# A change to a kernel

A Trainium2 kernel in raw Bass. Each change is traced through the code before it is run; then its result is given, and at the end why.

## The inputs

From the reference program:

~~~python
kernel_name = 'mk_adj_preln_d1_adj_r2_a1190a'
_drawn_inputs = setup_inputs
def setup_inputs(seed: int=0):
    np.random.seed(seed)
    _w = jnp.asarray
    def _rec_inputs():
        import jax
        import jax.numpy as jnp
        _gk = jax.random.key(seed)
        x = -0.0005207 + 1.001 * jax.random.normal(jax.random.fold_in(_gk, 1), (4096, 128), jnp.float32)
        _a = jax.random.bernoulli(jax.random.fold_in(_gk, 2), 0.00195312, (4096, 4096))
        _a = jnp.logical_or(_a, jnp.eye(4096, dtype=bool))
        _af = _a.astype(jnp.float32)
        _af = _af * jax.random.uniform(jax.random.fold_in(_gk, 3), (4096, 4096), jnp.float32, 0.05, 1)
        adj = _af
        return (x, adj)
    x, adj = _rec_inputs()
    def _L0_gnn_setup():
        import jax, jax.numpy as jnp
        import numpy as np
        D_IN = 128
        D_ATTN = 64
        STEPS = 2
        TOP_P = 0.9
        TAU = 1.0
        LN_EPS = 1e-05
        N_NODES = 4096
        def _top_p_attention(X, W1, W2, W3):
            q = X @ W1.T @ W2.T
            k = X @ W3.T
            logits = q @ k.T / TAU
            probs = jax.nn.softmax(logits, axis=-1)
            idx = jnp.argsort(-probs, axis=-1)
            sp = jnp.take_along_axis(probs, idx, axis=-1)
            cs = jnp.cumsum(sp, axis=-1)
            keep_sorted = cs - sp < TOP_P
            rows = jnp.arange(probs.shape[0])[:, None]
            mask = jnp.zeros(probs.shape, dtype=bool).at[rows, idx].set(keep_sorted)
            A = probs * mask
            return A / jnp.maximum(A.sum(-1, keepdims=True), 1e-12)
        key = jax.random.key(seed)
        ks = jax.random.split(key, 8)
        N, d, da, steps = (N_NODES, D_IN, D_ATTN, STEPS)
        X = jax.random.normal(ks[0], (N, d), dtype=jnp.float32)
        S = jax.random.uniform(ks[1], (N, N), dtype=jnp.float32)
        W1 = jax.random.normal(ks[2], (da, d), dtype=jnp.float32) / np.sqrt(d)
        W2 = jax.random.normal(ks[3], (da, da), dtype=jnp.float32) / np.sqrt(da)
        W3 = jax.random.normal(ks[4], (da, d), dtype=jnp.float32) / np.sqrt(d)
        U1 = jax.random.normal(ks[5], (steps, d, d), dtype=jnp.float32) / np.sqrt(d)
        U2 = jax.random.normal(ks[6], (steps, d, d), dtype=jnp.float32) / np.sqrt(d)
        ln_g = jnp.ones((d,), dtype=jnp.float32)
        ln_b = jnp.zeros((d,), dtype=jnp.float32)
        return {'X': X, 'S': S, 'W1': W1, 'W2': W2, 'W3': W3, 'U1': U1, 'U2': U2, 'ln_g': ln_g, 'ln_b': ln_b}
    _L0_gnn_all = _L0_gnn_setup()
    _L0_gnn_in = {k: v for k, v in _L0_gnn_all.items() if k in ('W1', 'W2', 'W3', 'U1', 'U2', 'ln_g', 'ln_b')}
    del _L0_gnn_all
    return {'x': x, 'adj': adj, 'L0_gnn_W1': _L0_gnn_in['W1'], 'L0_gnn_W2': _L0_gnn_in['W2'], 'L0_gnn_W3': _L0_gnn_in['W3'], 'L0_gnn_U1': _L0_gnn_in['U1'], 'L0_gnn_U2': _L0_gnn_in['U2'], 'L0_gnn_ln_g': _L0_gnn_in['ln_g'], 'L0_gnn_ln_b': _L0_gnn_in['ln_b']}
def setup_inputs(seed=0):
    import zlib
    import numpy as np
    out = dict(_drawn_inputs(seed))
    spreads = {'L0_gnn_ln_g': (1.0, 0.2), 'L0_gnn_ln_b': (0.0, 0.1)}
    factors = {}
    for name, (base, spread) in spreads.items():
        noise = np.random.default_rng([zlib.crc32(name.encode()), seed]).standard_normal(out[name].shape)
        drawn = base * np.exp(spread * noise) if base else spread * noise
        out[name] = jnp.asarray(drawn.astype(out[name].dtype))
    for name, factor in factors.items():
        out[name] = (out[name] * factor).astype(out[name].dtype)
    return out
~~~

## The kernel

This version passes the check below. Parts that the changes do not touch are left out, as marked.

~~~python
import math
from contextlib import ExitStack
import concourse.bass as bass
from concourse import mybir
F32 = mybir.dt.float32
BF16 = mybir.dt.bfloat16
I32 = mybir.dt.int32
U8 = mybir.dt.uint8
ALU = mybir.AluOpType
ACT = mybir.ActivationFunctionType
AX = mybir.AxisListType
P = 128
STEPS = 2
TOP_P = 0.9
LN_EPS = 1e-5
BANK = 512
# ... lines 17 to 26 left out
AHEAD_AGAIN = 14.0
SHRINK = 80.0
FEW = 30.0
LOWEST = -60.0
# ... lines 31 to 39 stand in the diff
    PAIRS = NT // 2
    CHUNK = 2 * BANK
    BUFS = 4
    NC = N // CHUNK
    NB = N // BANK
    JC = 4
# ... lines 46 to 54 stand in the diff
        def sb(name, shape, dt=F32):
            return ctx.enter_context(nc.sbuf_tensor(name, shape, dt))
        def sem(name):
            return ctx.enter_context(nc.semaphore(name))
        ps_logits = ctx.enter_context(nc.psum_tensor("ps_logits", [P, 2, CHUNK], F32))
        ps_turn = ctx.enter_context(nc.psum_tensor("ps_turn", [P, 2, BANK], F32))
        ps_att = ctx.enter_context(nc.psum_tensor("ps_att", [P, BANK], F32))
        ps_adj = ctx.enter_context(nc.psum_tensor("ps_adj", [P, BANK], F32))
        xa = sb("xa", [P, NT, D])
        xf = sb("xf", [P, NT, D])
        bufs = sb("bufs", [P, BUFS, N])
        probs_t = sb("probs_t", [P, NT, 2 * P])
        q_ab = sb("q_ab", [P, N], BF16)
        q_ac = sb("q_ac", [P, N], BF16)
# ... lines 69 to 74 stand in the diff
        fin = sb("fin", [P, 2, 2, 2 * D])
        z_base = fin[:, 0, :, D:2 * D]
        z_pair = sb("z_pair", [P, 2, D])
        eye_sb = sb("eye_sb", [P, P])
        root = sb("root", [P, 1])
        wq2 = sb("wq2", [D, 2, DA])
        wk2 = sb("wk2", [D, 2, DA])
        u_eye = sb("u_eye", [D, 2, 2 * D])
        u_last = sb("u_last", [D, 2, D])
# ... lines 84 to 88 left out
        stat = sb("stat", [P, 6, NT])
# ... lines 90 to 92 left out
        gram_half = sb("gram_half", [P, DA])
        key_gram = sb("key_gram", [DA, DA], BF16)
        key_parts = sb("key_parts", [P, NB + 1])
# ... lines 96 to 100 left out
        below = sb("below", [P, N])
        unused = sb("unused", [P, N], U8)
        q_spread = below[0:DA, 0:N // 2].bitcast(BF16)
        w1_sb = below[0:DA, 0:D]
        w2t_sb = below[0:DA, D:D + DA]
        MOST = NT - 2
        z_most = bufs[:, 0, 0:MOST * D].rearrange("p (t d) -> p t d", d=D)
        adj_rows = xf[:].rearrange("p t d -> p (t d)")
        squares = bufs[:, 1, :].rearrange("p (t d) -> p t d", d=D)
        gain = q_ab[:, 0:2 * D].bitcast(F32)
        shift = q_ab[:, 2 * D:4 * D].bitcast(F32)
# ... lines 112 to 126 left out
        row_sum = sb("row_sum", [P, NT])
        minus_one = sb("minus_one", [P, 1])
        minus_half = sb("minus_half", [P, 1])
        def build_tile(tile, tiles=2):
# ... lines 131 to 142 stand in the diff
        xt_ready = sem("xt_ready")
        xt_copied = sem("xt_copied")
# ... lines 145 to 154 stand in the diff
        exp_ready = sem("exp_ready")
        masked = sem("masked")
        kept_ready = sem("kept_ready")
        gram_ready = sem("gram_ready")
# ... lines 159 to 188 left out
        xa_most_loaded = sem("xa_most_loaded")
        xa_last_loaded = sem("xa_last_loaded")
        xf_most_loaded = sem("xf_most_loaded")
        xf_last_loaded = sem("xf_last_loaded")
        dve_seq = sem("dve_seq")
        pool_seq = sem("pool_seq")
        final_loaded = sem("final_loaded")
# ... lines 196 to 199 left out
        norm_parts = ((z_most, MOST, slice(0, MOST)), (z_pair[:], NT - MOST, slice(MOST, NT)))
        block = ctx.enter_context(nc.Block())
        def fill_of_turn(step, t):
            return FILLS * step + NB * t + 2 * max(0, (t - 1) // 2)
        def fill_of_finish(step, p):
            return fill_of_turn(step, min(2 * p + 2, NT - 1)) + NB
# ... lines 206 to 209 left out
        def passes(step, t):
            return PASSES[0] * t if step == 0 else PASSES[0] * NT + PASSES[1] * t
        STORES = 3
        def stored_before(step, p):
# ... lines 214 to 238 stand in the diff
                if step == 0:
                    sp.dma_start(rows(xa_dram, p), fin[:, 0, :, D:2 * D]).then_inc(stored, 16)
                    sp.dma_start(rows(xf_dram, p), fin[:, 1, :, D:2 * D]).then_inc(stored, 16)
            def load_base(p):
                if p > 0:
                    sp.wait_ge(z_ready, PAIRS + p)
                sp.dma_start(z_base, rows(z_dram, p)).then_inc(z_base_loaded, 16)
            for step in range(STEPS):
# ... lines 247 to 254 left out
                    if step == 1:
                        load_base(p)
                if step == 0:
# ... lines 258 to 293 stand in the diff
                        pe.wait_ge(turn_free, FILLS)
# ... lines 295 to 304 stand in the diff
                product(NB * step + NB - 1)
            def gram_of_keys(step):
                pe.wait_ge(gram_copied, step + 1)
                pe.matmul(ps_adj[:, 0:DA], gram[:], wk2[:, 0, :], start=True, stop=True).then_inc(half_ready, 1)
                pe.wait_ge(half_copied, step + 1)
                pe.matmul(ps_adj[0:DA, DA:2 * DA], wk2[:, 0, :], gram_half[:], start=True, stop=True)\
                    .then_inc(key_gram_ready, 1)
            def moments_of(step):
# ... lines 313 to 318 stand in the diff
                              start=True, stop=True).then_inc(spread_ready, 1)
                pe.wait_ge(key_sum_ready, step + 1)
                for t in range(NT):
                    pe.matmul(ps_turn[:, 0, 2 * t:2 * t + 2], q_ab[:, bass.ts(t, P)], key_sum[:], start=True, stop=True)
                pe.wait_ge(spread_used, NB * (step + 1))
                for t in range(NT):
                    mm = pe.matmul(ps_turn[:, 0, 2 * NT + t:2 * NT + t + 1], q_spread[:, bass.ts(t, P)], ones_half[0:DA, :],
                                   start=True, stop=True)
                mm.then_inc(moments_ready, 1)
            def turn_x(step, g):
                n = NB * step + g
                if n >= 2:
                    pe.wait_ge(xt_copied, n - 1)
                for j in range(BANK // P):
                    mm = pe.transpose(ps_turn[:, g % 2, j * P:(j + 1) * P], xa[:, 4 * g + j, :], eye_sb[:])
                mm.then_inc(xt_ready, 1)
            def product(n):
                pe.wait_ge(xt_copied, n + 1)
                if n >= 2:
                    pe.wait_ge(part1_sub, 2 * (n - 1))
                for w, weight in enumerate((wq2, wk2)):
                    mm = pe.matmul(ps_logits[:, n % 2, w * BANK:(w + 1) * BANK], weight[:].rearrange("p a b -> p (a b)"),
                                   x_t[n % 2], start=True, stop=True)
                mm.then_inc(qk_ready, 1)
            def logits_of(step, t, chunks=range(NC)):
                for c in chunks:
                    n = NC * NT * step + NC * t + c
                    if n >= 2:
                        pe.wait_ge(logits_taken, n - 1)
                    for b in range(2):
                        dst = ps_logits[:, c % 2, b * BANK:(b + 1) * BANK]
                        cols = slice((2 * c + b) * BANK, (2 * c + b + 1) * BANK)
                        for m, (q, k) in enumerate(((q_ab, k_ab), (q_ab, k_ba), (q_ac, k_ca))):
                            mm = pe.matmul(dst, q[:, bass.ts(t, P)], k[:, cols], start=(m == 0), stop=(m == 2))
                    mm.then_inc(logits_ready, 1)
            def turn(step, t):
# ... lines 355 to 357 left out
                for f in range(NB):
                    if base + f >= 2:
                        pe.wait_ge(turn_free, base + f - 1)
                    for j in range(BANK // P):
                        blk = BANK // P * f + j
                        mm = pe.transpose(ps_turn[:, f % 2, j * P:(j + 1) * P], bufs[:, buf, blk * P:(blk + 1) * P],
                                          eye_sb[:])
                    mm.then_inc(turn_full, 1)
            def att_product(step, p, tiles):
                if 0 in tiles:
                    pe.wait_ge(turn_free, fill_of_turn(step, 2 * p + 1) + NB)
                    if PAIRS * step + p > 0:
                        pe.wait_ge(att_copied, PAIRS * step + p)
                for j in tiles:
                    mm = pe.matmul(ps_att[:, 0:2 * P], xa[:, j, :], probs_t[:, j, :], start=(j == 0), stop=(j == NT - 1))
                if NT - 1 in tiles:
                    mm.then_inc(att_done, 1)
            def adj_product(step, p, chunks):
                n = PAIRS * step + p
                xf_in = xa if step == 0 else xf
                for c in chunks:
# ... lines 379 to 381 left out
                    for j in range(JC):
                        mm = pe.matmul(ps_adj[:, 0:2 * P], xf_in[:, JC * c + j, :], adj_buf[:, c % AB, j, :],
# ... lines 384 to 387 left out
                for tile in range(2):
                    mm = pe.matmul(ps_adj[:, tile * P:(tile + 1) * P], xf_in[:, 2 * p + tile, :], eye_sb[:], start=False,
                                   stop=(tile == 1), skip_group_check=True)
                mm.then_inc(adj_done, 1)
            def finish(step, p):
# ... lines 393 to 395 left out
                for b, (src, ready) in enumerate(((att_t, att_copied), (adj_out_t, adj_copied))):
                    pe.wait_ge(ready, n + 1)
                    pe.wait_ge(turn_free, base + b - 1)
                    for tile in range(2):
                        mm = pe.matmul(ps_turn[:, b, tile * 2 * D:tile * 2 * D + width], src[:, tile * P:(tile + 1) * P],
                                       (u_eye if step == 0 else u_last)[:, b, :], start=True, stop=True)
                    mm.then_inc(turn_full, 1)
# ... lines 403 to 415 stand in the diff
                    pe.wait_ge(xf_last_loaded, 16)
                for t in range(NT + 1):
                    p, odd = t // 2, t % 2
# ... lines 419 to 421 left out
                    if ahead:
                        logits_of(step, t + 3, range(0, 2))
# ... lines 424 to 427 left out
                    if ahead:
                        logits_of(step, t + 3, range(2, NC))
# ... lines 430 to 437 left out
        def _(act):
            def load_rows(t):
                if t > 0:
                    act.wait_ge(rows_summed, t)
                act.dma_start(adj_rows, adj[t * P:(t + 1) * P, :]).then_inc(rows_loaded, 16)
# ... lines 443 to 479 stand in the diff
                    act.wait_ge(qk_ready, n - 1)
                act.activation(x_t[n % 2], ps_turn[:, n % 2, :], ACT.Copy).then_inc(xt_copied, 1)
            def copy_grams(step):
                act.wait_ge(gram_ready, step + 1)
                act.activation(gram[:], ps_att[:, 0:D], ACT.Copy).then_inc(gram_copied, 1)
                act.wait_ge(half_ready, step + 1)
                act.activation(gram_half[:], ps_adj[:, 0:DA], ACT.Copy).then_inc(half_copied, 1)
                act.wait_ge(key_gram_ready, step + 1)
                act.activation(key_gram[:], ps_adj[0:DA, DA:2 * DA], ACT.Copy).then_inc(key_gram_copied, 1)
            def exp_of(step, t):
                n, buf = NT * step + t, t % BUFS
                act.wait_ge(max_ready, n + 1)
                for half in range(2):
                    cols = slice(half * (N // 2), (half + 1) * (N // 2))
                    act.activation(bufs[:, buf, cols], bufs[:, buf, cols], ACT.Exp, bias=neg_max[:, buf:buf + 1],
                                   accum_out=half_mass[:, buf, half:half + 1]).then_inc(exp_ready, 1)
            def evaluate(step, t):
# ... lines 497 to 503 left out
                act.activation(unused[:], bufs[:, buf, :], ACT.Relu, scale=-1.0, bias=point[:, buf, 0:1],
                               accum_out=raw[:, buf, 0:1]).then_inc(eval_ready, 1)
# ... lines 506 to 508 left out
                act.activation(unused[:], bufs[:, buf, :], ACT.Sign, scale=-1.0, bias=point[:, buf, 0:1],
                               accum_out=raw[:, buf, 1:2]).then_inc(eval_ready, 1)
            def count_again(step, t):
# ... lines 512 to 514 left out
                act.activation(unused[:], bufs[:, buf, :], ACT.Sign, scale=-1.0, bias=point[:, buf, 3:4],
                               accum_out=raw[:, buf, 2:3]).then_inc(eval_ready, 1)
            def take_turned(step, t):
                base, par = fill_of_turn(step, t), t % 2
                for f in range(NB):
                    act.wait_ge(turn_full, base + f + 1)
                    act.activation(probs_t[:, 4 * f:4 * f + 4, par * P:(par + 1) * P],
                                   ps_turn[:, f % 2, :].rearrange("p (j i) -> p j i", i=P),
                                   ACT.Copy).then_inc(turn_free, 1)
            def copy_adj(step, p):
# ... lines 525 to 528 left out
                act.activation(adj_out_t[:], ps_adj[:, 0:2 * P], ACT.Copy).then_inc(adj_copied, 1)
            def copy_att(step, p):
                n = PAIRS * step + p
                act.wait_ge(att_done, n + 1)
                act.activation(att_t[:], ps_att[:, 0:2 * P], ACT.Copy).then_inc(att_copied, 1)
            def take_finished(step, p, b):
# ... lines 535 to 545 left out
                for tile in range(2):
                    last = act.activation(fin[:, b, tile, 0:width], ps_turn[:, b, tile * 2 * D:tile * 2 * D + width],
                                          ACT.Copy, scale=inv[:, bass.ds(2 * p + tile, 1)])
                    last.then_inc(fin_ready, 1)
                act.drain().then_inc(turn_free, 1)
            def square(half):
                act.wait_ge(final_stat, 4 * half + 1)
                z, _, tiles = norm_parts[half]
                act.activation(squares[:, tiles, :], z, ACT.Square).then_inc(final_stat, 1)
            def root(half):
                act.wait_ge(final_stat, 4 * half + 3)
                tiles = norm_parts[half][2]
# ... lines 558 to 570 stand in the diff
                    count_again(step, 0)
                    evaluate(step, 1)
                for t in range(NT):
                    p, odd = t // 2, t % 2
                    if t > 0:
                        if step == 0:
                            load_rows(t)
# ... lines 578 to 584 left out
                    if t + 2 < NT:
                        exp_of(step, t + 2)
# ... lines 587 to 606 left out
        def _(pool):
# ... lines 608 to 612 left out
            def add_z(step, p):
# ... lines 614 to 619 left out
                if step == 0:
                    pool.tensor_tensor(z_pair[:], z_pair[:], xa[:, bass.ts(p, 2), :], ALU.add).then_inc(z_ready, 1)
# ... lines 622 to 625 left out
            def link(ins):
                links[0] += 1
                ins.then_inc(pool_seq, 1)
                pool.wait_ge(pool_seq, links[0])
            def beside(ins):
                links[0] += 1
                ins.then_inc(pool_seq, 1)
# ... lines 633 to 666 left out
            def first_guess(step, t):
# ... lines 668 to 671 left out
                of = slice(t, t + 1)
# ... lines 673 to 690 left out
                link(pool.tensor_scalar(minus_log_n, qi, qi, base[:, of], mul, sub))
                link(pool.tensor_scalar(minus_log_n, minus_log_n, 0.0, None, low))
                pool.sem_inc(density_ready, 1)
            def next_guess(step, t):
# ... lines 695 to 704 left out
                beside(pool.tensor_scalar(few, found, N - FEW, 2.0, ALU.is_gt, mul))
                link(pool.tensor_scalar(found, found, (AHEAD if step == 0 else 0.0) - N / 2.0, 8.0 * N, add, low))
# ... lines 707 to 730 left out
            def last_guess(step, t):
# ... lines 732 to 743 left out
                link(pool.tensor_scalar(move, move, count, 1.0, mul, low))
                link(pool.tensor_scalar(move, move, -0.8, None, high))
                link(pool.tensor_scalar(grown, move, tilt, 1.0, mul, add))
# ... lines 747 to 763 stand in the diff
                first_guess(step, 1)
                if step == 1:
                    last_guess(step, 0)
# ... lines 767 to 782 left out
            pool.wait_ge(final_loaded, 64)
            pool.tensor_tensor(xf[:], xf[:], shift.unsqueeze(1).to_broadcast([P, NT, D]), ALU.add).then_inc(shifted, 1)
        @block.vector
        def _(dve):
            chain = [0]
            def link(ins):
                chain[0] += 1
                ins.then_inc(dve_seq, 1)
                dve.wait_ge(dve_seq, chain[0])
# ... lines 792 to 838 stand in the diff
                    .then_inc(key_sum_ready, 1)
            def spread_moments(step):
                for g in range(NB):
                    n = NB * step + g
                    cols = slice(g * BANK, (g + 1) * BANK)
                    dve.wait_ge(spread_ready, n + 1)
                    dve.tensor_tensor(q_spread[:, cols], (ps_att, ps_adj)[g % 2][0:DA, :], q_ab[0:DA, cols], ALU.mult)\
                        .then_inc(spread_used, 1)
            def take(step, t, c):
                n, buf = NT * step + t, t % BUFS
                dve.wait_ge(logits_ready, NC * n + c + 1)
                if c == 0 and n >= BUFS:
                    last = n - BUFS
                    dve.wait_ge(turn_full, fill_of_turn(last // NT, last % NT) + NB)
                if c == 0 and n > 0:
                    dve.wait_ge(max_ready, n)
                dve.tensor_scalar(bufs[:, buf, c * CHUNK:(c + 1) * CHUNK], ps_logits[:, c % 2, :], 1.0, None,
                                  ALU.mult, ALU.max, accum_out=chunk_max[:, c:c + 1]).then_inc(logits_taken, 1)
            def maximum(step, t):
                n, buf = NT * step + t, t % BUFS
                dve.wait_ge(logits_taken, NC * n + NC)
                dve.tensor_reduce(neg_max[:, buf:buf + 1], chunk_max[:], AX.X, ALU.max, negate=True)\
                    .then_inc(max_ready, 1)
            assert NC == 4
            mul, add, sub, is_lt, is_le, is_ge, is_gt = (ALU.mult, ALU.add, ALU.subtract, ALU.is_lt, ALU.is_le,
# ... lines 864 to 869 left out
            def all_bad(other=lambda: None):
                link(dve.transpose(bad_t[:], bad[:]))
                link(dve.tensor_reduce(bad_any[:, 0:1], bad_t[:], AX.X, ALU.max))
# ... lines 873 to 877 left out
                dve.tensor_reduce(bad_any[0:1, 5:6], bad_any[0:1, 0:4], AX.X, ALU.max).then_inc(dve_seq, 1)
# ... lines 879 to 881 left out
            def window_cut(e, par, between=lambda: None):
                total, top = mass_of[:, par:par + 1], top_of[:, par:par + 1]
                link(dve.scalar_tensor_tensor(out=below[:], in0=e, scalar=top, in1=e, op0=is_le, op1=mul, accum_out=tail))
                link(dve.tensor_scalar(lack, total, TOP_P - 1.0, tail, mul, add))
                width = N // PIECES
# ... lines 887 to 909 left out
                link(dve.scalar_tensor_tensor(out=flags[:], in0=left, scalar=none, in1=right, op0=add, op1=is_ge,
                                              accum_out=bad[:, 0:1]))
# ... lines 912 to 936 left out
            def general_cut(e, par):
# ... lines 938 to 940 left out
                with dve.Fori(0, BISECTIONS) as _i:
                    restart()
                    link(dve.tensor_scalar(mid, low, high, 0.5, add, mul))
                    link(dve.scalar_tensor_tensor(out=below[:], in0=e, scalar=mid, in1=e, op0=is_gt, op1=mul,
                                                  accum_out=mass))
# ... lines 946 to 962 left out
            def search(step, t):
                par = t % BUFS
                e = bufs[:, par, :]
# ... lines 966 to 1003 left out
                dve.scalar_tensor_tensor(out=e, in0=e, scalar=cut_test, in1=e, op0=is_ge, op1=mul,
                                         accum_out=kept[:, t:t + 1]).then_inc(masked, 1)
                if t % 2:
                    pair = slice(t - 1, t + 1)
                    dve.wait_ge(masked, NT * step + t + 1)
                    link(dve.tensor_scalar(kept[:, pair], kept[:, pair], 1e-12, None, ALU.max))
                    dve.reciprocal(kept_inv[:, pair], kept[:, pair]).then_inc(kept_ready, 1)
            def invert_rows(p):
                dve.wait_ge(rows_summed, 2 * p + 2)
                link(dve.tensor_scalar(row_tmp[:], row_sum[:, bass.ts(p, 2)], 1.0, None, ALU.add))
# ... lines 1014 to 1025 stand in the diff
                    invert_rows(PAIRS - 1)
            restart()
            for half, (z, n, tiles) in enumerate(norm_parts):
                def over_rows(v):
                    return v.unsqueeze(2).to_broadcast([P, n, D])
                if half == 0:
                    dve.wait_ge(final_loaded, 64)
                else:
                    dve.wait_ge(z_ready, STEPS * PAIRS)
                link(dve.tensor_reduce(stat[:, 0, tiles], z, AX.X, ALU.add))
                link(dve.tensor_scalar(stat[:, 1, tiles], stat[:, 0, tiles], 1.0 / D, None, ALU.mult))
                dve.tensor_tensor(z, z, over_rows(stat[:, 1, tiles]), ALU.subtract).then_inc(final_stat, 1)
                dve.wait_ge(final_stat, 4 * half + 2)
                link(dve.tensor_reduce(stat[:, 0, tiles], squares[:, tiles, :], AX.X, ALU.add))
                dve.tensor_scalar(stat[:, 2, tiles], stat[:, 0, tiles], 1.0 / D, LN_EPS, ALU.mult, ALU.add)\
                    .then_inc(final_stat, 1)
                link(dve.tensor_tensor(z, z, gain.unsqueeze(1).to_broadcast([P, n, D]), ALU.mult))
                dve.wait_ge(final_stat, 4 * half + 4)
                link(dve.reciprocal(stat[:, 4, tiles], stat[:, 3, tiles]))
                link(dve.tensor_tensor(z, z, over_rows(stat[:, 4, tiles]), ALU.mult))
                if half == 0:
                    dve.wait_ge(shifted, 1)
                dve.tensor_tensor(xf[:, tiles, :], xf[:, tiles, :], z, ALU.add).then_inc(final_ready, 1)
def kernel(x, adj, L0_gnn_W1, L0_gnn_W2, L0_gnn_W3, L0_gnn_U1, L0_gnn_U2, L0_gnn_ln_g, L0_gnn_ln_b):
    import numpy as np
# ... lines 1051 to 1060 stand in the diff
        "u1_t": np.ascontiguousarray(np.asarray(L0_gnn_U1).transpose(0, 2, 1)),
        "u2_t": np.ascontiguousarray(np.asarray(L0_gnn_U2).transpose(0, 2, 1)),
        "ln_g": np.ascontiguousarray(L0_gnn_ln_g),
        "ln_b": np.ascontiguousarray(L0_gnn_ln_b),
# ... lines 1065 to 1071 stand in the diff
~~~

## The check

Each version is built for the chip and then run in the instruction-level simulator with its race detector on. The run must end, and the outputs must be finite and agree with the reference within bounds. A version can fail by a data race, a semaphore race, a deadlock, NaN or inf, wrong values, a read of memory that it has not written, or a refusal by the build. The simulator fills memory that was never written with NaN and refuses most reads of bytes that still belong to an earlier tile. The race detector takes semaphore waits and drains, with what follows from them, as order. Queue order serves between TensorE's matmuls and transposes, except in the row-tile case below; on another engine it does not order a compute instruction's write after an earlier compute instruction's read, whatever the distance. It also counts as data races, when nothing orders them, two engines on one PSUM bank and 32-partition quadrant, reads included; two matmuls from different row tiles of one tiling mode into one bank and quadrant; and two Pool instructions in which different Q7 cores both read or both write the same 16 partitions, the cores being counted from each operand's start partition. A wait on an engine's compute instruction covers its earlier compute instructions. Most reads of SBUF or PSUM bytes last written under another tensor's name are refused, padding included.

## Change 1, to the kernel above

~~~diff
--- before.py
+++ after.py
@@ -31,9 +31,9 @@
 PIECES = 16
 ROUNDS = 5
 def program(nc, x, adj, adj_t, w1, w2_t, w3_t, u1_t, u2_t, ln_g, ln_b, eye, out):
-    N, D = x.shape
+    _, NT, D = x.shape
+    N = NT * P
     DA = w1.shape[0]
-    NT = N // P
     LN2 = math.log(2.0)
     LOG_SCALE, LOG_SHIFT = LN2 * 2.0 ** -23, (0.043 - 127) * LN2
     LOG_NODES = math.log(N / math.sqrt(2 * math.pi))
@@ -46,9 +46,9 @@
     AB = 4
     AC = NT // JC
     FILLS = NT * NB + 2 * PAIRS
-    xa_dram = nc.dram_tensor("xa_next", [N, D], F32, kind="Internal").ap()
-    xf_dram = nc.dram_tensor("xf_next", [N, D], F32, kind="Internal").ap()
-    z_dram = nc.dram_tensor("z_sum", [N, D], F32, kind="Internal").ap()
+    xa_dram = nc.dram_tensor("xa_next", [P, NT, D], F32, kind="Internal").ap()
+    xf_dram = nc.dram_tensor("xf_next", [P, NT, D], F32, kind="Internal").ap()
+    z_dram = nc.dram_tensor("z_sum", [P, NT, D], F32, kind="Internal").ap()
     def tiled(ap):
         return ap.rearrange("(t p) d -> p t d", p=P)
     with ExitStack() as ctx:
@@ -69,6 +69,7 @@
         k_ab = sb("k_ab", [P, N], BF16)
         k_ba = sb("k_ba", [P, N], BF16)
         k_ca = sb("k_ca", [P, N], BF16)
+        warm = sb("warm", [P, 1])
         adj_buf = sb("adj_buf", [P, AB, JC, 2 * P])
         att_t = sb("att_t", [P, 2 * P])
         adj_out_t = sb("adj_out_t", [P, 2 * P])
@@ -131,12 +132,17 @@
             return probs_t[:, tile:tile + tiles, :].rearrange("p a b -> p (a b)")
         x_t = [build_tile(2 * i) for i in range(2)]
         rest = [[build_tile(4 + 4 * i + 2 * w) for w in range(2)] for i in range(2)]
-        part = [[[build_tile(12 + 6 * i + 3 * w + m, 1).bitcast(BF16) for m in range(3)] for w in range(2)]
-                for i in range(2)]
-        loaded_x = sem("loaded_x")
+        G = BANK // P
+        lo, hi = slice(0, DA), slice(DA, 2 * DA)
+        first = (q_ac, k_ca)
+        loaded_x = [sem(f"loaded_x{g}") for g in range(NB)]
         loaded_w = sem("loaded_w")
+        loaded_u = sem("loaded_u")
+        centred = sem("centred")
+        squared = sem("squared")
+        var_ready = sem("var_ready")
+        rooted = sem("rooted")
         normed = sem("normed")
-        squared = sem("squared")
         consts = sem("consts")
         wq_ready = sem("wq_ready")
         w_ready = sem("w_ready")
@@ -145,10 +151,9 @@
         qk_ready = sem("qk_ready")
         part1_ready = sem("part1_ready")
         part1_sub = sem("part1_sub")
-        qk_split = sem("qk_split")
+        part2_ready = sem("part2_ready")
         part3_ready = sem("part3_ready")
-        k_ba_placed = sem("k_ba_placed")
-        k_ca_placed = sem("k_ca_placed")
+        placed = sem("placed")
         logits_ready = sem("logits_ready")
         logits_taken = sem("logits_taken")
         max_ready = sem("max_ready")
@@ -214,25 +219,21 @@
             return 16 * (STORES * p if step == 0 else STORES * PAIRS + p)
         @block.sync
         def _(sp):
-            sp.dma_start(xa[:], tiled(x)).then_inc(loaded_x, 16)
-            sp.dma_start(eye_sb[:], eye).then_inc(loaded_w, 16)
-            sp.dma_start(w1_sb, w1).then_inc(loaded_w, 16)
-            sp.dma_start(w2t_sb, w2_t).then_inc(loaded_w, 16)
-            for half in range(2):
-                sp.dma_start(wk2[:, half, :], w3_t).then_inc(loaded_w, 16)
+            for g in range(NB):
+                sp.dma_start(xa[:, bass.ts(g, G), :], x[:, bass.ts(g, G), :]).then_inc(loaded_x[g], 16)
             for b, u_t in enumerate((u2_t, u1_t)):
-                sp.dma_start(u_eye[:, b, 0:D], u_t[0]).then_inc(loaded_w, 16)
-                sp.dma_start(u_eye[:, b, D:2 * D], eye).then_inc(loaded_w, 16)
-                sp.dma_start(u_last[:, b, :], u_t[1]).then_inc(loaded_w, 16)
+                sp.dma_start(u_eye[:, b, 0:D], u_t[0]).then_inc(loaded_u, 16)
+                sp.dma_start(u_eye[:, b, D:2 * D], eye).then_inc(loaded_u, 16)
+                sp.dma_start(u_last[:, b, :], u_t[1]).then_inc(loaded_u, 16)
             def load_adj(step, p, chunks):
                 n = AC * (PAIRS * step + p)
                 for c in chunks:
-                    src = adj_t[c * JC * P:(c + 1) * JC * P, bass.ts(p, 2 * P)].rearrange("(j q) i -> q j i", q=P)
+                    src = adj_t[p, :, bass.ts(c, JC), :]
                     if n + c >= AB:
                         sp.wait_ge(adj_used, n - AB + c + 1)
                     sp.dma_start(adj_buf[:, c % AB], src).then_inc(adj_loaded[c % AB], 16)
             def rows(ap, p):
-                return tiled(ap)[:, bass.ts(p, 2), :]
+                return ap[:, bass.ts(p, 2), :]
             def store(step, p):
                 sp.wait_ge(z_ready, PAIRS * step + p + 1)
                 sp.dma_start(rows(z_dram, p), z_pair[:]).then_inc(stored, 16)
@@ -258,36 +259,37 @@
                     load_adj(1, 0, range(AB))
                     sp.wait_ge(stored, stored_before(0, PAIRS - 1))
                     sp.wait_ge(rows_summed, NT)
-                    sp.dma_start(xf[:, 0:MOST, :], tiled(xf_dram)[:, 0:MOST, :]).then_inc(xf_most_loaded, 16)
+                    sp.dma_start(xf[:, 0:MOST, :], xf_dram[:, 0:MOST, :]).then_inc(xf_most_loaded, 16)
                     sp.wait_ge(att_done, PAIRS)
-                    sp.dma_start(xa[:, 0:MOST, :], tiled(xa_dram)[:, 0:MOST, :]).then_inc(xa_most_loaded, 16)
+                    sp.dma_start(xa[:, 0:MOST, :], xa_dram[:, 0:MOST, :]).then_inc(xa_most_loaded, 16)
                     store(0, PAIRS - 1)
                     sp.wait_ge(stored, stored_before(1, 0))
-                    sp.dma_start(xa[:, MOST:NT, :], tiled(xa_dram)[:, MOST:NT, :]).then_inc(xa_last_loaded, 16)
-                    sp.dma_start(xf[:, MOST:NT, :], tiled(xf_dram)[:, MOST:NT, :]).then_inc(xf_last_loaded, 16)
+                    sp.dma_start(xa[:, MOST:NT, :], xa_dram[:, MOST:NT, :]).then_inc(xa_last_loaded, 16)
+                    sp.dma_start(xf[:, MOST:NT, :], xf_dram[:, MOST:NT, :]).then_inc(xf_last_loaded, 16)
             sp.wait_ge(adj_done, STEPS * PAIRS)
-            sp.dma_start(xf[:], tiled(x)).then_inc(final_loaded, 16)
+            sp.dma_start(xf[:], x).then_inc(final_loaded, 16)
             sp.wait_ge(logits_ready, STEPS * NT * NC)
             sp.dma_start(gain, ln_g.unsqueeze(0).to_broadcast([P, D])).then_inc(final_loaded, 16)
             sp.dma_start(shift, ln_b.unsqueeze(0).to_broadcast([P, D])).then_inc(final_loaded, 16)
             sp.wait_ge(turn_full, fill_of_turn(1, NT - BUFS) + NB)
             sp.wait_ge(stored, stored_before(1, PAIRS - 1))
-            sp.dma_start(z_most, tiled(z_dram)[:, 0:MOST, :]).then_inc(final_loaded, 16)
+            sp.dma_start(z_most, z_dram[:, 0:MOST, :]).then_inc(final_loaded, 16)
             for half, tiles in enumerate((slice(0, MOST), slice(MOST, NT))):
                 sp.wait_ge(final_ready, half + 1)
                 sp.dma_start(tiled(out)[:, tiles, :], xf[:, tiles, :]).then_inc(out_stored, 16)
             sp.wait_ge(out_stored, 32)
         @block.tensor
         def _(pe):
-            pe.wait_ge(loaded_w, 16 * 11)
+            pe.wait_ge(loaded_w, 16 * 5)
             for half in range(2):
                 mm = pe.matmul(ps_att[:, half * DA:(half + 1) * DA], w1_sb, w2t_sb, start=True, stop=True)
             mm.then_inc(wq_ready, 1)
             def build_qk(step):
                 for g in range(NB):
                     n = NB * step + g
+                    if step == 0:
+                        pe.wait_ge(normed, g + 1)
                     if step == 0 and g == 0:
-                        pe.wait_ge(normed, 1)
                         pe.wait_ge(w_ready, 1)
                     if step == 1 and g == 0:
                         pe.wait_ge(xa_most_loaded, 16)
@@ -295,10 +297,10 @@
                     if step == 1 and g == NB - 1:
                         pe.wait_ge(xa_last_loaded, 16)
                     turn_x(step, g)
-                    for j in range(BANK // P):
-                        rows = xa[:, 4 * g + j, :]
+                    for j in range(G):
+                        rows = xa[:, G * g + j, :]
                         mm = pe.matmul(ps_att[:, 0:D], rows, rows, start=(g == 0 and j == 0),
-                                       stop=(g == NB - 1 and j == BANK // P - 1))
+                                       stop=(g == NB - 1 and j == G - 1))
                     if g > 0:
                         product(n - 1)
                 mm.then_inc(gram_ready, 1)
@@ -313,6 +315,7 @@
                 pe.wait_ge(key_gram_copied, step + 1)
                 for g in range(NB):
                     n = NB * step + g
+                    pe.wait_ge(placed, n + 1)
                     if g >= 2:
                         pe.wait_ge(spread_used, n - 1)
                     pe.matmul((ps_att, ps_adj)[g % 2][0:DA, :], key_gram[:], q_ab[0:DA, g * BANK:(g + 1) * BANK],
@@ -403,13 +406,14 @@
             for step in range(STEPS):
                 build_qk(step)
                 gram_of_keys(step)
-                pe.wait_ge(qk_split, NB * (step + 1))
-                pe.wait_ge(k_ca_placed, NB * (step + 1))
-                pe.wait_ge(k_ba_placed, NB * (step + 1))
-                logits_of(step, 0)
                 moments_of(step)
-                logits_of(step, 1)
+                pe.wait_ge(part2_ready, 3 * NB * (step + 1))
+                pe.wait_ge(part3_ready, 2 * NB * (step + 1))
+                for t in range(2):
+                    logits_of(step, t)
                 logits_of(step, 2)
+                if step == 0:
+                    pe.wait_ge(loaded_u, 16 * 6)
                 pe.wait_ge(moments_copied, step + 1)
                 if step == 1:
                     pe.wait_ge(xf_most_loaded, 16)
@@ -443,37 +447,51 @@
             def sum_rows(t):
                 act.wait_ge(rows_loaded, 16 * (t + 1))
                 act.activation(adj_rows, adj_rows, ACT.Copy, accum_out=row_sum[:, t:t + 1]).then_inc(rows_summed, 1)
-            load_rows(0)
-            act.wait_ge(squared, 1)
-            act.activation(bufs[:, 0, :], xa[:].rearrange("p t d -> p (t d)"), ACT.Square).then_inc(squared, 1)
-            act.wait_ge(squared, 3)
-            act.activation(stat[:, 3, :], stat[:, 2, :], ACT.Sqrt).then_inc(squared, 1)
-            act.wait_ge(wq_ready, 1)
-            act.activation(wq2[:].rearrange("p a b -> p (a b)"), ps_att[:, 0:2 * DA], ACT.Copy).then_inc(w_ready, 1)
+            act.dma_start(eye_sb[:], eye).then_inc(loaded_w, 16)
+            act.dma_start(w1_sb, w1).then_inc(loaded_w, 16)
+            act.dma_start(w2t_sb, w2_t).then_inc(loaded_w, 16)
+            for half in range(2):
+                act.dma_start(wk2[:, half, :], w3_t).then_inc(loaded_w, 16)
+            def square_x(g):
+                act.wait_ge(centred, g + 1)
+                act.activation(bufs[:, 0, bass.ts(g, BANK)], xa[:, bass.ts(g, G), :].rearrange("p t d -> p (t d)"),
+                               ACT.Square).then_inc(squared, 1)
+            def root_x(g):
+                act.wait_ge(var_ready, g + 1)
+                act.activation(stat[:, 3, bass.ts(g, G)], stat[:, 2, bass.ts(g, G)], ACT.Sqrt).then_inc(rooted, 1)
             def build_qk(step):
-                first, end = NB * step, NB * (step + 1)
-                lo, hi = slice(0, DA), slice(DA, 2 * DA)
-                take_x(first)
-                for n in range(first, end):
+                start, end = NB * step, NB * (step + 1)
+                if step == 0:
+                    square_x(0)
+                    square_x(1)
+                    root_x(0)
+                    square_x(2)
+                    root_x(1)
+                    act.wait_ge(wq_ready, 1)
+                    act.activation(wq2[:].rearrange("p a b -> p (a b)"), ps_att[:, 0:2 * DA], ACT.Copy).then_inc(w_ready, 1)
+                take_x(start)
+                if step == 0:
+                    square_x(3)
+                    root_x(2)
+                    load_rows(0)
+                for n in range(start, end):
+                    g, i = n - start, n % 2
+                    cols = bass.ts(g, BANK)
+                    act.wait_ge(qk_ready, n + 1)
+                    for w in range(2):
+                        act.activation(first[w][:, cols], ps_logits[:, i, w * BANK:(w + 1) * BANK], ACT.Copy,
+                                       accum_out=key_parts[:, g:g + 1] if w else None).then_inc(part1_ready, 1)
                     if n + 1 < end:
                         take_x(n + 1)
-                    i = n % 2
-                    act.wait_ge(qk_ready, n + 1)
-                    if n >= 2:
-                        act.wait_ge(qk_split, n - 1)
-                        act.wait_ge(k_ca_placed, n - 1)
-                        act.wait_ge(k_ba_placed, n - 1)
-                    for w in range(2):
-                        act.activation(part[i][w][0], ps_logits[:, i, w * BANK:(w + 1) * BANK], ACT.Copy,
-                                       accum_out=key_parts[:, n - first:n - first + 1] if w else None)\
-                            .then_inc(part1_ready, 1)
-                    for w in range(2):
-                        act.wait_ge(part1_sub, 2 * n + w + 1)
-                        act.activation(part[i][w][1], rest[i][w], ACT.Copy).then_inc(part1_ready, 1)
-                    act.wait_ge(part1_ready, 4 * n + 4)
-                    cols = slice((n - first) * BANK, (n - first + 1) * BANK)
-                    act.activation(k_ba[lo, cols], part[i][1][1][lo, :], ACT.Copy)
-                    act.activation(k_ba[hi, cols], part[i][1][0][hi, :], ACT.Copy).then_inc(k_ba_placed, 1)
+                    act.wait_ge(part1_sub, 2 * n + 1)
+                    act.activation(q_ab[hi, cols], rest[i][0][hi, :], ACT.Copy).then_inc(part2_ready, 1)
+                    act.wait_ge(part1_sub, 2 * n + 2)
+                    act.activation(k_ab[hi, cols], rest[i][1][hi, :], ACT.Copy).then_inc(part2_ready, 1)
+                    act.activation(k_ba[lo, cols], rest[i][1][lo, :], ACT.Copy).then_inc(part2_ready, 1)
+                    if step == 0 and g + 4 < NB:
+                        square_x(g + 4)
+                    if step == 0 and g + 3 < NB:
+                        root_x(g + 3)
             def take_x(n):
                 act.wait_ge(xt_ready, n + 1)
                 if n >= 2:
@@ -558,13 +576,10 @@
                 act.activation(stat[:, 3, tiles], stat[:, 2, tiles], ACT.Sqrt).then_inc(final_stat, 1)
             for step in range(STEPS):
                 build_qk(step)
-                act.wait_ge(qk_split, NB * (step + 1))
-                act.wait_ge(k_ca_placed, NB * (step + 1))
-                act.wait_ge(k_ba_placed, NB * (step + 1))
                 copy_grams(step)
-                exp_of(step, 0)
                 act.wait_ge(moments_ready, step + 1)
                 act.activation(moment[:], ps_turn[:, 0, 0:3 * NT], ACT.Copy).then_inc(moments_copied, 1)
+                exp_of(step, 0)
                 exp_of(step, 1)
                 evaluate(step, 0)
                 if step == 1:
@@ -747,17 +762,16 @@
                 link(pool.tensor_scalar(grown, grown, move, 1.0, mul, add))
                 link(pool.tensor_scalar(top_of[:, par:par + 1], grown, second, few, mul, high))
                 pool.sem_inc(guess_ready, 1)
-            def place_k(step):
-                lo, hi = slice(0, DA), slice(DA, 2 * DA)
+            def place_parts(step):
                 for g in range(NB):
                     n = NB * step + g
-                    cols = slice(g * BANK, (g + 1) * BANK)
-                    parts = part[n % 2][1]
-                    pool.wait_ge(part3_ready, n + 1)
-                    pool.tensor_copy(k_ca[lo, cols], parts[2][lo, :])
-                    pool.tensor_copy(k_ca[hi, cols], parts[0][hi, :]).then_inc(k_ca_placed, 1)
+                    cols = bass.ts(g, BANK)
+                    pool.wait_ge(part1_ready, 2 * n + 1)
+                    pool.tensor_copy(q_ab[lo, cols], q_ac[lo, cols])
+                    pool.wait_ge(part1_ready, 2 * n + 2)
+                    pool.tensor_copy(k_ba[hi, cols], k_ca[hi, cols]).then_inc(placed, 1)
             for step in range(STEPS):
-                place_k(step)
+                place_parts(step)
                 prepare(step)
                 first_guess(step, 0)
                 next_guess(step, 0)
@@ -792,47 +806,63 @@
             def restart():
                 dve.sem_clear(dve_seq)
                 chain[0] = 0
-            def spread(v):
-                return v.unsqueeze(2).to_broadcast([P, NT, D])
-            dve.wait_ge(loaded_x, 16)
             link(dve.memset(bad[:], 0.0))
             link(dve.memset(window_sum[:, 0:1], 0.0))
             link(dve.memset(tests[:, 0:1], 0.0))
-            link(dve.tensor_reduce(stat[:, 0, :], xa[:], AX.X, ALU.add))
-            link(dve.tensor_scalar(stat[:, 1, :], stat[:, 0, :], 1.0 / D, None, ALU.mult))
-            dve.tensor_tensor(xa[:], xa[:], spread(stat[:, 1, :]), ALU.subtract).then_inc(squared, 1)
-            dve.wait_ge(squared, 2)
-            link(dve.tensor_reduce(stat[:, 0, :], bufs[:, 0, :].rearrange("p (t d) -> p t d", d=D), AX.X, ALU.add))
-            dve.tensor_scalar(stat[:, 2, :], stat[:, 0, :], 1.0 / D, LN_EPS, ALU.mult, ALU.add).then_inc(squared, 1)
-            dve.wait_ge(squared, 4)
-            link(dve.reciprocal(stat[:, 4, :], stat[:, 3, :]))
-            link(dve.tensor_tensor(xa[:], xa[:], spread(stat[:, 4, :]), ALU.mult))
-            dve.tensor_scalar(xa[:], xa[:], 0.0, None, ALU.max).then_inc(normed, 1)
+            def over_rows_of(g, row):
+                return stat[:, row, bass.ts(g, G)].unsqueeze(2).to_broadcast([P, G, D])
+            def centre_x(g):
+                x_g, of = xa[:, bass.ts(g, G), :], bass.ts(g, G)
+                dve.wait_ge(loaded_x[g], 16)
+                link(dve.tensor_reduce(stat[:, 0, of], x_g, AX.X, ALU.add))
+                link(dve.tensor_scalar(stat[:, 1, of], stat[:, 0, of], 1.0 / D, None, ALU.mult))
+                dve.tensor_tensor(x_g, x_g, over_rows_of(g, 1), ALU.subtract).then_inc(centred, 1)
+            def variance_of(g):
+                of = bass.ts(g, G)
+                dve.wait_ge(squared, g + 1)
+                link(dve.tensor_reduce(stat[:, 0, of], bufs[:, 0, bass.ts(g, BANK)].rearrange("p (t d) -> p t d", d=D),
+                                       AX.X, ALU.add))
+                dve.tensor_scalar(stat[:, 2, of], stat[:, 0, of], 1.0 / D, LN_EPS, ALU.mult, ALU.add).then_inc(var_ready, 1)
+            def norm_x(g):
+                x_g, of = xa[:, bass.ts(g, G), :], bass.ts(g, G)
+                dve.wait_ge(rooted, g + 1)
+                link(dve.reciprocal(stat[:, 4, of], stat[:, 3, of]))
+                dve.scalar_tensor_tensor(out=x_g, in0=x_g, scalar=0.0, in1=over_rows_of(g, 4), op0=ALU.max, op1=ALU.mult)\
+                    .then_inc(normed, 1)
             def build_qk(step):
-                lo, hi = slice(0, DA), slice(DA, 2 * DA)
+                if step == 0:
+                    centre_x(0)
+                    centre_x(1)
+                    variance_of(0)
+                    centre_x(2)
+                    norm_x(0)
+                    variance_of(1)
+                    centre_x(3)
+                    norm_x(1)
+                    variance_of(2)
                 for g in range(NB):
                     n = NB * step + g
                     i = n % 2
-                    cols = slice(g * BANK, (g + 1) * BANK)
+                    cols = bass.ts(g, BANK)
                     for w in range(2):
-                        dve.wait_ge(part1_ready, 4 * n + w + 1)
-                        dve.tensor_tensor(rest[i][w], ps_logits[:, i, w * BANK:(w + 1) * BANK], part[i][w][0],
+                        dve.wait_ge(part1_ready, 2 * n + w + 1)
+                        if w == 1:
+                            dve.tensor_copy(k_ab[lo, cols], k_ca[lo, cols])
+                        dve.tensor_tensor(rest[i][w], ps_logits[:, i, w * BANK:(w + 1) * BANK], first[w][:, cols],
                                           ALU.subtract).then_inc(part1_sub, 1)
-                    for w in (1, 0):
-                        if w == 1:
-                            dve.tensor_copy(q_ab[lo, cols], part[i][0][0][lo, :])
-                            dve.tensor_copy(q_ac[lo, cols], part[i][0][0][lo, :])
-                            dve.tensor_copy(k_ab[lo, cols], part[i][1][0][lo, :])
-                        dve.wait_ge(part1_ready, 4 * n + 2 + w + 1)
-                        ins = dve.tensor_tensor(part[i][w][2], rest[i][w], part[i][w][1], ALU.subtract)
-                        if w == 1:
-                            ins.then_inc(part3_ready, 1)
-                            dve.tensor_copy(k_ab[hi, cols], part[i][1][1][hi, :])
-                        else:
-                            link(ins)
-                            dve.tensor_copy(q_ab[hi, cols], part[i][0][1][hi, :])
-                            dve.tensor_copy(q_ac[hi, cols], part[i][0][2][hi, :]).then_inc(qk_split, 1)
-                dve.wait_ge(part1_ready, 4 * NB * (step + 1))
+                    if step == 0 and g + 4 < NB:
+                        centre_x(g + 4)
+                    if step == 0 and g + 3 < NB:
+                        variance_of(g + 3)
+                    if step == 0 and g + 2 < NB:
+                        norm_x(g + 2)
+                    dve.wait_ge(part2_ready, 3 * n + 1)
+                    dve.tensor_tensor(q_ac[hi, cols], rest[i][0][hi, :], q_ab[hi, cols], ALU.subtract)\
+                        .then_inc(part3_ready, 1)
+                    dve.wait_ge(part2_ready, 3 * n + 3)
+                    dve.tensor_tensor(k_ca[lo, cols], rest[i][1][lo, :], k_ba[lo, cols], ALU.subtract)\
+                        .then_inc(part3_ready, 1)
+                dve.wait_ge(part1_ready, 2 * NB * (step + 1))
                 link(dve.tensor_reduce(key_parts[:, NB:NB + 1], key_parts[:, 0:NB], AX.X, ALU.add))
                 link(dve.tensor_copy(key_sum[:, 0:1], key_parts[:, NB:NB + 1]))
                 dve.tensor_tensor(key_sum[:, 1:2], key_parts[:, NB:NB + 1], key_sum[:, 0:1], ALU.subtract)\
@@ -1014,12 +1044,11 @@
                 dve.reciprocal(row_inv[:, bass.ts(p, 2)], row_tmp[:]).then_inc(row_inv_ready, 1)
             for step in range(STEPS):
                 build_qk(step)
+                spread_moments(step)
                 for t in range(3):
                     for c in range(NC):
                         take(step, t, c)
                     maximum(step, t)
-                    if t == 0:
-                        spread_moments(step)
                 for t in range(NT):
                     search(step, t)
                 if step == 0:
@@ -1051,10 +1080,11 @@
     import concourse.bacc as bacc
     from concourse.bass_utils import run_bass_kernel_spmd as run
     nc = bacc.Bacc("TRN2", target_bir_lowering=False, num_devices=1, dynamic_dma_scratch_size=1024)
+    n = x.shape[0]
     arrays = {
-        "x": np.ascontiguousarray(x),
+        "x": np.ascontiguousarray(np.asarray(x).reshape(n // P, P, -1).transpose(1, 0, 2)),
         "adj": np.ascontiguousarray(adj),
-        "adj_t": np.ascontiguousarray(np.asarray(adj).T),
+        "adj_t": np.ascontiguousarray(np.asarray(adj).reshape(n // (2 * P), 2 * P, n // P, P).transpose(0, 3, 2, 1)),
         "w1": np.ascontiguousarray(L0_gnn_W1),
         "w2_t": np.ascontiguousarray(np.asarray(L0_gnn_W2).T),
         "w3_t": np.ascontiguousarray(np.asarray(L0_gnn_W3).T),
@@ -1065,7 +1095,7 @@
         "eye": np.eye(P, dtype=np.float32),
     }
     args = [nc.dram_tensor(n, a.shape, F32, kind="ExternalInput").ap() for n, a in arrays.items()]
-    out = nc.dram_tensor("out", arrays["x"].shape, F32, kind="ExternalOutput").ap()
+    out = nc.dram_tensor("out", x.shape, F32, kind="ExternalOutput").ap()
     program(nc, *args, out)
     r = run(nc, [arrays], core_ids=[0])
     return r.results[0]["out"]
~~~

### Trace

1. Hunks in order.
- `x.shape` is unpacked as `_, NT, D`. The DRAM temporaries become `[P, NT, D]`. `warm` is added.
- The `part` views vanish. `G`, `lo`, `hi` and `first = (q_ac, k_ca)` appear. `loaded_x` becomes eight semaphores; `loaded_u`, `centred`, `var_ready`, `rooted`, `part2_ready` and `placed` are new.
- SP loads x in 8 groups, the u weights on `loaded_u`, and adj_t in a new layout.
- PE waits `normed` per group and `placed` per spread, and runs `moments_of` before the logits.
- ACT issues the weight loads, squares and roots by group, and writes q_ac, k_ca, q_ab hi, k_ab hi and k_ba lo.
- Pool copies q_ab lo and k_ba hi. DVE normalises by group, subtracts, and runs `spread_moments` before the takes.
- The host rearranges x and adj.

2. Layouts. Host x is `reshape(32,128,128).transpose(1,0,2)`, so element [p,t,d] is row 128t+p, which is what `tiled(x)` gave. Element [p,q,J,i] of adj_t is adj[256p+i, 128J+q]; `adj_t[p, :, bass.ts(c, JC), :]` gives [q,j,i] with J=4c+j, as the old rearrange did. The temporaries are stored and loaded through the same `[P, NT, D]` indexing. `out` keeps [4096,128] from `x.shape`, with `tiled(out)` still applied. Values agree.

3. Load counts. ACT issues eye, w1, w2t and two wk2 halves: 5 × 16 = 80, and PE waits `16 * 5`. SP issues 2 × 3 u loads: 96, and PE waits `16 * 6` before any `finish`. Both are full sums, so early engine completions cannot satisfy them. Each x group has its own semaphore.

4. Can the normalisation pipeline deadlock?
- ACT runs square 0, square 1, root 0, square 2, root 1, wq2 copy, take_x(0), square 3, root 2. DVE runs centre 0, 1, var 0, centre 2, norm 0, var 1, centre 3, norm 1, var 2.
- Root 0 needs `var_ready` 1, from var 0, which needs `squared` 1. Square 2 needs centre 2, after var 0. Root 1 needs var 1, behind norm 0, which needs `rooted` 1. Root 2 needs var 2, which needs `squared` 3. All precede.
- take_x(0) needs PE's turn_x(0), which needs `normed` 1 and `w_ready`; the wq2 copy is earlier on ACT.
- Trip n=0: `qk_ready` 1 comes from product(0), issued at PE's g=1 after `normed` 2. DVE then runs centre 4, var 3 (`squared` 4) and norm 2 (`rooted` 3), all already supplied, and waits `part2_ready`. ACT's part 2 needs only `part1_sub` 1 and 2.
- Trip n=3: ACT does square 7 and root 6; DVE does centre 7, var 6 (square 6 came at ACT trip 2) and norm 5 (root 5, also trip 2). Last trips: root 7 at g=4, norm 7 at g=5. PE's g=7 needs `normed` 8 and then issues product(6), which ACT awaits only at n=6. No cycle.

5. Normalisation memory. `norm_x` overwrites x_g after `rooted` g+1; ACT issued square g earlier, so its read is covered, and ACT had waited for `centred`. Row 0 of `stat` is rewritten by variance only after linked reads. max(x,0) times a positive reciprocal equals the old relu of the product. Both SBUF inputs start at partition 0, in one quadrant as the Trainium skill's VectorE page asks.

6. The split values. The first copy puts a in all of q_ac and k_ca. Then q_ab=(a,b), q_ac=(a,c), k_ab=(a,b), k_ba=(b,a), k_ca=(c,a). Pool supplies q_ab lo and k_ba hi; DVE supplies k_ab lo and both c parts; ACT supplies the b parts. The three products are the previous ones.

7. Does DVE overwrite bytes that another read still needs? q_ac hi is written after `part2_ready` 3n+1; ACT had waited `part1_sub` 2n+1, which covers DVE's own read of q_ac. Pool reads only q_ac lo. k_ca lo is written after 3n+3, behind ACT's wait for `part1_sub` 2n+2, covering both the k_ab copy and the subtraction. Pool reads only k_ca hi. Partitions are disjoint, so both are ordered.

8. Reuse of `rest[i][w]` at n+2. ACT's reads at n are covered by DVE's wait for 3n+3. DVE's own part-3 read at n precedes subtraction n+1 on DVE; ACT waited for `part1_sub` 2n+4 before issuing first copies of n+2, and DVE waits for those through `part1_ready`. With n=0: ACT waits for 4, then increments to 5, which DVE awaits. A wait on a compute instruction covers that engine's earlier compute instructions, so this same-engine write after read is ordered.

9. PSUM banks. Product n writes banks 2(n%2) and 2(n%2)+1 after `part1_sub` 2(n-1), that is, both subtractions of n-2, each behind ACT's copy of its bank. ACT's w=1 copy beside DVE's w=0 subtraction uses another bank. ps_turn is guarded by `xt_copied` n-1. Spread g=0 writes ps_att and g=1 writes ps_adj after `key_gram_copied`, hence after the gram and half copies; g≥2 waits `spread_used` n-1. Moments write ps_turn bank 0 after product(7) waited `xt_copied` 8. The logits wait `part3_ready` 16 in step 0, so every subtraction has left ps_logits.

10. Moments before the logits: is q_ab complete? `placed` n+1 covers Pool's first copy too. The full-height q_ab read follows `key_sum_ready`, which DVE raises after `part2_ready` 24, so the hi half is written. DVE's q_ab read in `spread_moments` follows `spread_ready`, itself behind `placed`. DVE reaches `spread_moments` directly after `build_qk`, and ACT reaches `copy_grams` then the `moments_ready` wait; neither waits on logits. Before the logits PE holds `placed`, `part2_ready` 24 and `part3_ready` 16, which cover all five operands.

11. Step 1. First copies follow `qk_ready`, and PE issued every step 0 logits matmul earlier, so q and k are free. Pool's step 0 read of q_ac lo is behind `placed`. ACT's new `moment` write follows `moments_ready`, behind `placed` 16, which Pool gives only after its step 0 work. Lines 767 to 782 are left out; Pool's last step 0 work supplies `z_ready` for the last store, needed for `xa_last_loaded`, so it cannot depend on step 1's later groups. `rest` in probs_t follows PE's earlier attention reads.

12. Pool cores. The lo copies keep natural cores. The hi copy starts at partition 64 for both operands, so full-height Pool instructions use other cores on those partitions; Pool's waits on `consts` and `z_ready` stand before the hi copies, and its wait on `moments_copied`, behind `placed`, stands after them. The later `shift` read of q_ab counts cores from 0, as the lo write did.

13. Space and bytes. `warm` is never accessed and adds a few bytes; the exact total cannot be formed. `bufs[:, 0]` squares are read by DVE before the takes, through `part3_ready`, PE and `logits_ready`. `below` as q_spread is overwritten only after PE's w1 product, since spread follows it.

14. Weighing: no printed access lacks an order and no wait lacks its increments. The riskiest new access is DVE writing c into `k_ca[lo, cols]` over data just read; `dve.wait_ge(part2_ready, 3 * n + 3)` closes it. What remains is left-out lines and builder limits such as the semaphore count. The forecast is a pass.

Verdict before the run: it passes the check (chance of passing: 83 in 100).

### Result

The version passed the check.

## Why change 1 passed

A near version failed with a data race:

~~~text
RaceCondition: Single-core race (core 0)
WRITE(k_ca) without proper synchronization with prior op READ(k_ca) which is DVE instruction #92, but this WRITE is only synchronized with DVE instructions through #91.
Prior Instruction I-16301 : DVE TensorCopy out=[dt.bfloat16@k_ab_set+3072:[[4096, 64], [1, 512]]] in=[dt.bfloat16@k_ca_set+3072:[[4096, 64], [1, 512]]] 
Current Instruction I-16305 : DVE TensorTensor wait:S[part2_ready]>=21 out=[dt.bfloat16@k_ca_set+3072:[[4096, 64], [1, 512]]] in=[dt.float32@probs_t_set+1536:[[8192, 64], [1, 512]], dt.bfloat16@k_ba_set+3072:[[4096, 64], [1, 512]]] op=AluOpType.subtract  update:S[part3_ready]++1
~~~

From that version to this one:

~~~diff
--- before.py
+++ after.py
@@ -847,7 +847,8 @@
                     for w in range(2):
                         dve.wait_ge(part1_ready, 2 * n + w + 1)
+                        if w == 1:
+                            dve.tensor_copy(k_ab[lo, cols], k_ca[lo, cols])
                         dve.tensor_tensor(rest[i][w], ps_logits[:, i, w * BANK:(w + 1) * BANK], first[w][:, cols],
                                           ALU.subtract).then_inc(part1_sub, 1)
-                    dve.tensor_copy(k_ab[lo, cols], k_ca[lo, cols])
                     if step == 0 and g + 4 < NB:
                         centre_x(g + 4)
~~~

The riskiest place is DVE writing c into `k_ca[lo, cols]`, which DVE has just read to fill k_ab. The checker's stated rule decides: on an engine other than TensorE, queue order does not order a compute instruction's write after an earlier compute instruction's read, and a wait on a compute instruction covers that engine's earlier compute instructions.

Here `dve.tensor_copy(k_ab[lo, cols], k_ca[lo, cols])` stands before the w = 1 subtraction, whose `.then_inc(part1_sub, 1)` ACT awaits as 2n+2. ACT then raises `part2_ready`, and DVE waits for 3n+3 before the write, so the copy is covered.

In the near version the copy followed that subtraction. The message says so: the copy is DVE instruction #92, and the write is synchronized only through #91, which fits the w = 1 subtraction. Its wait of 21 is 3n+3 at n = 6, and offset 3072 is 6 × 512.

The code also explains why n = 6 is named. In step 0, `centre_x`, `variance_of` or `norm_x` puts a linked wait after the copy for g = 0 to 5; from g = 6 there is none. Step 1 would lack it in every group (not run).

On a chip. No chip run of this version is shown, and a pass in the simulator leaves that open.

The trace in hindsight. Step 7 decided it: the wait for `part1_sub` 2n+2 is said to cover "both the k_ab copy and the subtraction", which holds only because the copy precedes the increment; the near version's message confirms that. Step 14 names the same write and the same closing wait.

The recounts agree: 80 and 96 for the loads, 24 and 16 before the logits, and 4 then 5 for the reuse of `rest`.

Step 11 leaned on left-out Pool lines, step 13 could form no space total, and step 14 left builder limits such as the semaphore count open. The pass settles these for the build and the simulator only.

To carry over. When a split value is overwritten in place after the same engine copies it out, check that the copy is issued before the instruction whose increment starts the round trip that the overwrite waits on. Check also a trip without the incidental linked waits, such as the last groups.
